# A change to a kernel

A Trainium2 kernel in Tile for eight cores. Each change is traced through the code before it is run; then its result is given, and at the end why.

## The inputs

From the reference program:

~~~python
kernel_name = 'mk_adj_preln_d4_adj_r2_39b4b2'
~~~

The reference program's inputs, by name, type and shape, before any split over the cores:

~~~text
x: bfloat16 [2048, 256]
adj: bfloat16 [2048, 2048]
L0_gnn_Wks: bfloat16 [8, 256, 64]
L0_gnn_Wqs: bfloat16 [8, 256, 64]
L0_gnn_Wvs: bfloat16 [8, 256, 64]
L0_gnn_Wo: bfloat16 [8, 64, 256]
L1_gnn_W: bfloat16 [256, 256]
L1_gnn_b: bfloat16 [256]
L2_gnn_W1: bfloat16 [128, 256]
L2_gnn_b1: bfloat16 [128]
L2_gnn_W2: bfloat16 [256, 128]
L2_gnn_b2: bfloat16 [256]
L3_gnn_W_node: bfloat16 [256, 256]
L3_gnn_b_node: bfloat16 [256]
L3_gnn_K: bfloat16 [4, 256, 256]
L3_gnn_A_self: bfloat16 [4, 256]
L3_gnn_A_neigh: bfloat16 [4, 256]
~~~

## The kernel

This version passes the check below.

~~~python
import math
import concourse.bass as bass
import concourse.tile as tile
from concourse import mybir
BF = mybir.dt.bfloat16
F32 = mybir.dt.float32
ALU = mybir.AluOpType
ACTF = mybir.ActivationFunctionType
GROUPS = [list(range(8))]
EPS = 1e-5
def input_shard_spec():
    eight = ("core_a", "core_b", "hbm")
    return {"x": (eight, None), "adj": (eight, None)}
def kernel(tc: tile.TileContext, ins: dict, outs: list) -> None:
    nc = tc.nc
    x, adj, out = ins["x"], ins["adj"], outs[0]
    E = mybir.EngineType
    with (
        tc.sbuf_pool(name="const", bufs=1) as cp,
        tc.sbuf_pool(name="work", bufs=3) as wp,
        tc.psum_pool(name="ps_s", bufs=2) as ps_s,
        tc.psum_pool(name="ps_o", bufs=1) as ps_o,
        tc.psum_pool(name="ps_p", bufs=2) as ps_p,
        tc.psum_pool(name="ps_x", bufs=1) as ps_x,
        tc.manual_schedule(engines={E.PE, E.Activation, E.DVE, E.Pool, E.SP}),
    ):
        pid = nc.vector.partition_id()
        own = [nc.vector.snap(pid * 256 + t * 128, min_val=0, max_val=7 * 256 + 128) for t in range(2)]
        own2 = [nc.vector.snap(pid * 2 + t, min_val=0, max_val=15) for t in range(2)]
        nc.scalar.preload_act_table_set("natural_log_exp_and_others")
        xo = cp.tile([128, 2, 256], BF, name="xo")
        nc.sync.dma_start(out=xo[:], in_=x.rearrange("(t p) f -> p t f", p=128))
        wk = cp.tile([128, 2, 8, 64], BF, name="wk")
        wv = cp.tile([128, 2, 8, 64], BF, name="wv")
        wq = cp.tile([128, 2, 8, 64], BF, name="wq")
        def load_w(w, name, h0, h1):
            for t in range(2):
                nc.sync.dma_start(out=w[:, t, h0:h1, :], in_=ins[name][h0:h1, t * 128:(t + 1) * 128, :].rearrange("h p k -> p h k"))
        an = [cp.tile([128, 2048], BF, name=f"an{t}") for t in range(2)]
        load_w(wk, "L0_gnn_Wks", 0, 4)
        nc.sync.dma_start(out=an[0][:], in_=adj[0:128, :])
        load_w(wq, "L0_gnn_Wqs", 0, 4)
        load_w(wv, "L0_gnn_Wvs", 0, 4)
        nc.sync.dma_start(out=an[1][:], in_=adj[128:256, :])
        def late_loads():
            load_w(wk, "L0_gnn_Wks", 4, 8)
            load_w(wv, "L0_gnn_Wvs", 4, 8)
            load_w(wq, "L0_gnn_Wqs", 4, 8)
            nc.sync.dma_start(out=wo[:], in_=ins["L0_gnn_Wo"].rearrange("h k o -> (h k) o").rearrange("(g p) o -> p g o", p=128))
            nc.sync.dma_start(out=w1l[:], in_=ins["L1_gnn_W"].rearrange("(t p) o -> p t o", p=128))
            nc.sync.dma_start(out=b1l[:], in_=ins["L1_gnn_b"][None, :])
            nc.sync.dma_start(out=w2a[:], in_=ins["L2_gnn_W1"][:, :])
            nc.sync.dma_start(out=b2a[:], in_=ins["L2_gnn_b1"][:, None])
            nc.sync.dma_start(out=w2b[:], in_=ins["L2_gnn_W2"].rearrange("(t p) k -> p t k", p=128))
            nc.sync.dma_start(out=b2b[:], in_=ins["L2_gnn_b2"][None, :])
            nc.sync.dma_start(out=wn[:], in_=ins["L3_gnn_W_node"].rearrange("(t p) o -> p t o", p=128))
            nc.sync.dma_start(out=bn[:], in_=ins["L3_gnn_b_node"].rearrange("(t p) -> p t", p=128), allow_slow_non_contiguous=True)
            nc.sync.dma_start(out=k3[:], in_=ins["L3_gnn_K"].rearrange("h (t p) f -> p h t f", p=128))
        wo = cp.tile([128, 4, 256], BF, name="wo")
        w1l = cp.tile([128, 2, 256], BF, name="w1l")
        b1l = cp.tile([1, 256], BF, name="b1l")
        w2a = cp.tile([128, 256], BF, name="w2a")
        b2a = cp.tile([128, 1], BF, name="b2a")
        w2b = cp.tile([128, 2, 128], BF, name="w2b")
        b2b = cp.tile([1, 256], BF, name="b2b")
        wn = cp.tile([128, 2, 256], BF, name="wn")
        bn = cp.tile([128, 2], BF, name="bn")
        k3 = cp.tile([128, 4, 2, 256], BF, name="k3")
        idf = cp.tile([128, 128], F32, name="idf")
        ident = cp.tile([128, 128], BF, name="ident")
        idx = cp.tile([128, 128], BF, name="idx")
        ones = cp.tile([128, 128], BF, name="ones")
        epst = cp.tile([128, 1], F32, name="epst")
        nc.vector.memset(idf[:], 1.0)
        nc.gpsimd.affine_select(out=idf[:], in_=idf[:], pattern=[[-1, 128]], compare_op=ALU.is_equal, fill=0.0, base=0, channel_multiplier=1)
        nc.vector.memset(epst[:], EPS)
        nc.vector.memset(ones[:], 1.0)
        qbd = [cp.tile([128, 512], BF, name=f"qbd{g}") for g in range(4)]
        myk = [cp.tile([128, 256], BF, name=f"myk{g}") for g in range(4)]
        myv = cp.tile([128, 4, 2, 2, 65], BF, name="myv")
        nc.gpsimd.memset(myv[:, :, :, :, 64:65], 1.0)
        nc.gpsimd.memset(qbd[0][:], 0.0)
        pwarm = ps_s.tile([128, 2, 512], F32, tag="s", name="pwarm")
        def warm(n, pool=None):
            pz = pool.tile([128, 512], F32, tag="p", name="pwarm2")[:] if pool else pwarm[:, 0, :]
            for _ in range(n):
                nc.tensor.matmul(pz, lhsT=ones[:], rhs=qz[:], start=True, stop=True)
        qz = cp.tile([128, 512], BF, name="qz")
        nc.vector.memset(qz[:], 0.0)
        warm(7)
        evk = [cp.tile([128, 8, 256], BF, name=f"evk{g}") for g in range(4)]
        evv = [cp.tile([128, 8, 2, 2, 65], BF, name=f"evv{g}") for g in range(4)]
        class LayerNorm:
            def __init__(self, src, dst, factor=None, root=True):
                self.src, self.dst, self.factor, self.root = src, dst, factor, root
                self.st, self.mv, self.lv, self.rs = ([wp.tile([128, n], F32, tag=f"{c}{t}", name=f"{c}{t}") for t in range(2)] for c, n in (("st", 6), ("mv", 2), ("lv", 1), ("rs", 1)))
                self.rl = [wp.tile([128, 256], BF, tag=f"rl{t}", name=f"rl{t}") for t in range(2)]
            def stats(self, t):
                nc.vector.bn_stats(self.st[t][:], self.src(t))
                nc.vector.bn_aggr(self.mv[t][:], self.st[t][:])
            def deviation(self, t):
                if self.root:
                    nc.scalar.activation(self.rs[t][:], self.mv[t][:, 1:2], ACTF.Abs_reciprocal_sqrt, bias=epst[:])
                else:
                    nc.scalar.activation(self.lv[t][:], self.mv[t][:, 1:2], ACTF.Ln, bias=epst[:])
                    nc.scalar.activation(self.rs[t][:], self.lv[t][:], ACTF.Exp, scale=-0.5)
            def center(self, t):
                nc.vector.tensor_scalar(self.rl[t][:], self.src(t), self.mv[t][:, 0:1], 0.0, ALU.subtract, ALU.max)
            def scale(self, t):
                if self.factor is None:
                    nc.vector.tensor_scalar(self.dst(t), self.rl[t][:], self.rs[t][:], None, ALU.mult)
                else:
                    nc.vector.tensor_scalar(self.dst(t), self.rl[t][:], self.rs[t][:], self.factor(t), ALU.mult, ALU.mult)
        hno = cp.tile([128, 2, 256], BF, name="hno")
        hto = [cp.tile([128, 2, 128], BF, name=f"hto{t}") for t in range(2)]
        ln = LayerNorm(lambda t: xo[:, t, :], lambda t: hno[:, t, :], root=False)
        ln.stats(0)
        ln.deviation(0)
        ln.center(0)
        nc.vector.tensor_copy(ident[:], idf[:])
        ln.scale(0)
        ln.stats(1)
        ln.deviation(1)
        ln.center(1)
        def transpose_h(t):
            pt = ps_p.tile([128, 2, 128], BF, tag="p", name="pt")
            for f in range(2):
                nc.tensor.transpose(pt[:, f, :], hno[:, t, f * 128:(f + 1) * 128], ident[:])
            (nc.scalar.copy if t == 0 else nc.vector.tensor_copy)(hto[t][:], pt[:])
        transpose_h(0)
        warm(3)
        ln.scale(1)
        transpose_h(1)
        nc.vector.tensor_scalar(idx[:], idf[:], math.exp(0.01), None, ALU.mult)
        def project_k(g, copy):
            pk = ps_p.tile([128, 2, 128], F32, tag="p", name="pk")
            for t in range(2):
                for f in range(2):
                    nc.tensor.matmul(pk[:, t, :], lhsT=wk[:, f, 2 * g:2 * g + 2, :], rhs=hto[t][:, f, :], start=f == 0, stop=f == 1)
            copy(myk[g][:], pk[:].rearrange("p t i -> p (t i)"))
        def project_q(g, copy, pool=ps_p, tag="p"):
            pq = pool.tile([128, 2, 128], F32, tag=tag, name="pq")
            for t in range(2):
                for f in range(2):
                    nc.tensor.matmul(pq[:, t, :], lhsT=wq[:, f, 2 * g:2 * g + 2, :], rhs=hto[t][:, f, :], start=f == 0, stop=f == 1)
            for h in range(2):
                dst = qbd[g][h * 64:h * 64 + 64, :]
                dst = dst.rearrange("p (t h q) -> p t h q", t=2, h=2)[:, :, h, :] if g == 3 else dst.rearrange("p (h t q) -> p h t q", t=2, h=2)[:, h]
                copy(dst, pq[h * 64:h * 64 + 64])
        def project_v(g, copy):
            pv = ps_p.tile([128, 2, 2, 64], F32, tag="p", name="pv")
            for t in range(2):
                for f in range(2):
                    nc.tensor.matmul(pv[:, t], lhsT=hto[t][:, f, :], rhs=wv[:, f, 2 * g:2 * g + 2, :], start=f == 0, stop=f == 1)
            copy(myv[:, g, :, :, 0:64], pv[:])
        at = cp.tile([128, 16, 256], BF, name="at")
        am = [cp.tile([128, 4, 256], BF, name=f"am{c}") for c in range(4)]
        anb = [cp.tile([128, 128], BF, name=f"anb{t}") for t in range(2)]
        def self_loops(t):
            blk = an[t][:, bass.ds(own[t], 128)]
            nc.vector.tensor_copy(anb[t][:], blk)
            nc.vector.tensor_tensor(blk, anb[t][:], idx[:], ALU.max)
        st_pa = {}
        def adj_t(m):
            pool, tag = (ps_o, "o") if m == 0 else (ps_x, "x") if m % 4 else (ps_p, "p")
            pa = pool.tile([128, 2, 256], BF, tag=tag, name="pa")
            for j in range(2):
                for t in range(2):
                    nc.tensor.transpose(pa[:, j, t * 128:(t + 1) * 128], an[t][:, (m + j) * 128:(m + j + 1) * 128], ident[:])
            nc.vector.tensor_copy(am[m // 4][:, m % 4:m % 4 + 2, :], pa[:])
            nc.gpsimd.tensor_copy(at[:, m:m + 2, :], am[m // 4][:, m % 4:m % 4 + 2, :])
        def own_block():
            pa = ps_p.tile([128, 2, 128], BF, tag="p", name="pb")
            for t in range(2):
                nc.tensor.transpose(pa[:, t, :], anb[t][:], ident[:])
            for t in range(2):
                nc.vector.tensor_copy(at[:, bass.ds(own2[t], 1), t * 128:(t + 1) * 128], pa[:, t:t + 1, :])
        dg = cp.tile([128, 2], F32, name="dg")
        ri = cp.tile([128, 2], F32, name="ri")
        ide = cp.tile([128, 2], F32, name="ide")
        z = cp.tile([128, 2], F32, name="z")
        zb = cp.tile([128, 256], BF, name="zb")
        a3 = cp.tile([128, 16, 256], BF, name="a3")
        bb1 = cp.tile([128, 256], F32, name="bb1")
        w12 = cp.tile([128, 2, 256], BF, name="w12")
        b12 = cp.tile([128, 256], F32, name="b12")
        wnt = cp.tile([128, 2, 256], BF, name="wnt")
        w3 = cp.tile([128, 2, 256], BF, name="w3")
        b3 = cp.tile([128, 256], F32, name="b3")
        rsm = cp.tile([128, 2], F32, name="rsm")
        rnz = cp.tile([128, 2], F32, name="rnz")
        de = cp.tile([128, 2], F32, name="de")
        zd = cp.tile([128, 2, 128], BF, name="zd")
        w2bt = cp.tile([128, 256], BF, name="w2bt")
        b2r = cp.tile([128, 128], BF, name="b2r")
        bnr = cp.tile([128, 2, 128], BF, name="bnr")
        tri = cp.tile([128, 8, 256], BF, name="tri")
        trj = cp.tile([128, 16, 128], BF, name="trj")
        def row_sums(lvl):
            n = 8 >> lvl
            src = at if lvl == 0 else tri
            nc.gpsimd.tensor_tensor(tri[:, 0:n, :], src[:, 0:n, :], src[:, n:2 * n, :], ALU.add)
        def column_sums(lvl):
            n = 128 >> lvl
            src = at if lvl == 0 else trj
            nc.gpsimd.tensor_tensor(trj[:, :, 0:n], src[:, :, 0:n], src[:, :, n:2 * n], ALU.add)
        def degrees1():
            pd = ps_p.tile([128, 2], F32, tag="p", name="pd")
            for t in range(2):
                nc.tensor.matmul(pd[:, t:t + 1], lhsT=tri[:, 0, t * 128:(t + 1) * 128], rhs=ones[:, 0:1], start=t == 0, stop=True, skip_group_check=True)
            nc.vector.tensor_copy(dg[:], pd[:])
        def degrees2():
            nc.vector.tensor_scalar(rnz[:], dg[:], 1.0, 0.0, ALU.add, ALU.not_equal)
            nc.vector.tensor_scalar(rsm[:], dg[:], 1.0, 1e-30, ALU.add, ALU.max)
            nc.gpsimd.memset(ri[:], -0.5)
            nc.gpsimd.tensor_tensor(ri[:], rsm[:], ri[:], ALU.pow)
            nc.gpsimd.tensor_tensor(ri[:], ri[:], rnz[:], ALU.mult)
        def degrees3():
            nc.vector.tensor_scalar(z[:], dg[:], 0.0, None, ALU.is_equal)
            nc.vector.scalar_tensor_tensor(de[:], z[:], 2048.0, dg[:], ALU.mult, ALU.add)
            nc.vector.reciprocal(ide[:], de[:])
            for t in range(2):
                nc.vector.tensor_scalar(zd[:, t, :], ident[:], z[:, t:t + 1], None, ALU.mult)
        def degrees4():
            pz = ps_p.tile([128, 2, 128], F32, tag="p", name="pz")
            for t in range(2):
                nc.tensor.matmul(pz[:, t, :], lhsT=ones[:], rhs=zd[:, t, :], start=True, stop=True)
            nc.vector.tensor_copy(zb[:], pz[:].rearrange("p t i -> p (t i)"))
        def add_z(m0, m1):
            for m in range(m0, m1, 2):
                nc.gpsimd.tensor_tensor(a3[:, m:m + 2, :], at[:, m:m + 2, :], zb[:].unsqueeze(1).to_broadcast([128, 2, 256]), ALU.add)
        def weights1():
            pb = ps_p.tile([128, 256], F32, tag="p", name="pb1")
            nc.tensor.matmul(pb[:], lhsT=ones[0:1, :], rhs=b1l[:], start=True, stop=True)
            nc.scalar.copy(bb1[:], pb[:])
        def weights2a():
            pw = ps_p.tile([128, 256], BF, tag="p", name="pw")
            for t in range(2):
                nc.tensor.transpose(pw[:, t * 128:(t + 1) * 128], w2b[:, t, :], ident[:])
            nc.scalar.copy(w2bt[:], pw[:])
        def weights2b():
            pw2 = ps_p.tile([128, 2, 256], F32, tag="p", name="pw2")
            for f in range(2):
                nc.tensor.matmul(pw2[:, f, :], lhsT=w2a[:, f * 128:(f + 1) * 128], rhs=w2bt[:], start=True, stop=True)
            nc.scalar.copy(w12[:], pw2[:])
        def weights2c():
            pb2 = ps_p.tile([128, 256], F32, tag="p", name="pb2")
            nc.tensor.matmul(pb2[:], lhsT=b2r[:], rhs=w2bt[:], start=True, stop=False)
            nc.tensor.matmul(pb2[:], lhsT=ones[0:1, :], rhs=b2b[:], start=False, stop=True)
            nc.scalar.copy(b12[:], pb2[:])
        def weights3a():
            pwn = ps_s.tile([128, 2, 256], BF, tag="s", name="pwn")
            for t in range(2):
                for f in range(2):
                    nc.tensor.transpose(pwn[:, f, t * 128:(t + 1) * 128], wn[:, t, f * 128:(f + 1) * 128], ident[:])
            nc.scalar.copy(wnt[:], pwn[:])
        def weights3b(a):
            pw3 = ps_s.tile([128, 256], F32, tag="s", name="pw3")
            for h in range(4):
                for d in range(2):
                    nc.tensor.matmul(pw3[:], lhsT=wnt[:, d, a * 128:(a + 1) * 128], rhs=k3[:, h, d, :], start=h + d == 0, stop=h == 3 and d == 1)
            nc.scalar.mul(w3[:, a, :], pw3[:], 0.25)
        def weights3c():
            pb3 = ps_s.tile([128, 256], F32, tag="s", name="pb3")
            for h in range(4):
                for d in range(2):
                    nc.tensor.matmul(pb3[:], lhsT=bnr[:, d, :], rhs=k3[:, h, d, :], start=h + d == 0, stop=h == 3 and d == 1)
            nc.scalar.mul(b3[:], pb3[:], 0.25)
        st_e, st_s, st_po, st_on = {}, {}, {}, {}
        x1 = cp.tile([128, 2, 256], F32, name="x1")
        px = {}
        def scores(k):
            s = st_s[k] = ps_s.tile([128, 2, 512], F32, tag="s", name="s")
            if k < 24:
                g, c = divmod(k, 8)
                for i in range(2):
                    nc.tensor.matmul(s[:, i, :], lhsT=evk[g][:, c, i * 128:(i + 1) * 128], rhs=qbd[g][:], start=True, stop=True)
            else:
                t, c = divmod(k - 24, 4)
                for m in range(4):
                    nc.tensor.matmul(
                        s[:, m // 2, m % 2 * 256:m % 2 * 256 + 256], lhsT=evk[3][:, 2 * c + m // 2, m % 2 * 128:m % 2 * 128 + 128],
                        rhs=qbd[3][:, t * 256:t * 256 + 256], start=m % 2 == 0, stop=True, skip_group_check=True)
        def expo(k):
            e = st_e[k] = wp.tile([128, 1024], BF, tag="e", name="e", bufs=6)
            nc.scalar.activation(e[:], st_s.pop(k)[:].rearrange("p m q -> p (m q)"), ACTF.Exp, scale=0.125)
        def mask(k):
            e = st_e[k]
            if k < 24:
                e = e[:].rearrange("p (m h q) -> p m h q", m=2, h=2)
                a = am[k % 8 // 2][:, 2 * (k % 2):2 * (k % 2) + 2, :].unsqueeze(2).to_broadcast([128, 2, 2, 256])
            else:
                t, c = divmod(k - 24, 4)
                e = e[:].rearrange("p (m h q) -> p m h q", m=4, h=2)
                a = am[c][:, :, t * 128:t * 128 + 128].unsqueeze(2).to_broadcast([128, 4, 2, 128])
            nc.vector.tensor_tensor(e, e, a, ALU.mult)
        def values(k):
            if k < 24:
                g, c = divmod(k, 8)
                if c == 0:
                    st_po[g] = ps_o.tile([128, 2, 2, 65], F32, tag="o", name="po")
                po, e = st_po[g], st_e.pop(k)[:].rearrange("p (m h q) -> p m h q", m=2, h=2)
                for i in range(2):
                    for t in range(2):
                        for hh in range(2):
                            nc.tensor.matmul(
                                po[:, t, hh, :], lhsT=e[:, i, hh, t * 128:(t + 1) * 128], rhs=evv[g][:, c, i, hh, :],
                                start=c + i + t + hh == 0, stop=c == 7 and i == 1, skip_group_check=True)
            else:
                t, c = divmod(k - 24, 4)
                if c == 0:
                    st_po[3 + t] = ps_o.tile([128, 2, 65], F32, tag="o", name="po")
                po, e = st_po[3 + t], st_e.pop(k)[:].rearrange("p (m h q) -> p m h q", m=4, h=2)
                for m in range(4):
                    for hh in range(2):
                        nc.tensor.matmul(
                            po[:, hh, :], lhsT=e[:, m, hh, :], rhs=evv[3][:, 2 * c + m // 2, m % 2, hh, :],
                            start=c + m + hh == 0, stop=c == 3 and m == 3, skip_group_check=True)
        def normalize(g):
            po = st_po.pop(g)
            if g < 3:
                po = po[:].rearrange("p t h k -> p (t h) k")
            else:
                po = po[:]
            n = 4 if g < 3 else 2
            rec = rec_all[:, 4 * g:4 * g + 4] if g < 3 else rec_all[:, 6 + 2 * g:8 + 2 * g]
            on = st_on[g] = wp.tile([128, n, 64], BF, tag="on", name="on")
            nc.vector.reciprocal(rec, po[:, :, 64])
            nc.vector.tensor_tensor(on[:], po[:, :, 0:64], rec.unsqueeze(2).to_broadcast([128, n, 64]), ALU.mult)
        st_ot = {}
        rec_all = cp.tile([128, 16], F32, name="rec_all")
        okc = cp.tile([128, 16], F32, name="okc")
        okf = cp.tile([128, 16], BF, name="okf")
        okn = cp.tile([128, 1], BF, name="okn")
        oki = cp.tile([1, 1], mybir.dt.int32, name="oki")
        def safe_sums():
            nc.vector.tensor_scalar(okc[:], rec_all[:], 1e-18, 1e25, ALU.max, ALU.min)
            nc.vector.scalar_tensor_tensor(okf[:], okc[:], 1.0, rec_all[:], ALU.mult, ALU.is_equal, accum_out=okn[:])
            pk = ps_o.tile([1, 1], F32, tag="o", name="pok")
            nc.tensor.matmul(pk[:], lhsT=okn[:], rhs=ones[:, 0:1], start=True, stop=True)
            nc.scalar.copy(oki[:], pk[:])
        def exact_attention():
            bias = cp.tile([128, 2048], F32, name="xbias")
            sc = cp.tile([128, 2048], F32, name="xsc")
            pr = cp.tile([128, 2048], BF, name="xpr")
            prt = cp.tile([128, 16, 128], BF, name="xprt")
            mx = cp.tile([128, 1], F32, name="xmx")
            xrec = cp.tile([128, 1], F32, name="xrec")
            xon = cp.tile([128, 4, 2, 64], BF, name="xon")
            xot = cp.tile([128, 4, 128], BF, name="xot")
            for t in range(2):
                nc.vector.tensor_scalar(bias[:], an[t][:], 0.0, 1.0, ALU.not_equal, ALU.subtract)
                nc.vector.tensor_scalar(bias[:], bias[:], 1e16, None, ALU.mult)
                diag = bias[:, bass.ds(own[t], 128)]
                nc.vector.scalar_tensor_tensor(diag, idf[:], 0.01, diag, ALU.mult, ALU.add)
                for g in range(4):
                    for hh in range(2):
                        c0 = t * 256 + hh * 128 if g == 3 else hh * 256 + t * 128
                        for j in range(2):
                            s = ps_s.tile([128, 2, 512], F32, tag="s", name="xs")
                            for i in range(2):
                                c = 4 * j + 2 * i
                                nc.tensor.matmul(s[:, i, :], lhsT=qbd[g][:, c0:c0 + 128], rhs=evk[g][:, c:c + 2, :], start=True, stop=True)
                            nc.vector.scalar_tensor_tensor(
                                sc[:, j * 1024:j * 1024 + 1024], s[:].rearrange("p m q -> p (m q)"), 0.125, bias[:, j * 1024:j * 1024 + 1024], ALU.mult, ALU.add)
                        nc.vector.tensor_reduce(mx[:], sc[:], mybir.AxisListType.X, ALU.max)
                        nc.vector.tensor_scalar(mx[:], mx[:], -1.0, None, ALU.mult)
                        nc.scalar.activation(pr[:], sc[:], ACTF.Exp, bias=mx[:])
                        for j in range(2):
                            pp = ps_p.tile([128, 8, 128], BF, tag="p", name="xpp")
                            for i in range(8):
                                m = 8 * j + i
                                nc.tensor.transpose(pp[:, i, :], pr[:, m * 128:m * 128 + 128], ident[:])
                            nc.vector.tensor_copy(prt[:, 8 * j:8 * j + 8, :], pp[:])
                        po = ps_o.tile([128, 65], F32, tag="o", name="xpo")
                        for m in range(16):
                            nc.tensor.matmul(po[:], lhsT=prt[:, m, :], rhs=evv[g][:, m // 2, m % 2, hh, :], start=m == 0, stop=m == 15)
                        nc.vector.reciprocal(xrec[:], po[:, 64:65])
                        nc.vector.tensor_scalar(xon[:, g, hh, :], po[:, 0:64], xrec[:], None, ALU.mult)
                pt = ps_p.tile([128, 4, 128], BF, tag="p", name="xpt")
                for g in range(4):
                    nc.tensor.transpose(pt[:, g, :], xon[:, g].rearrange("p a b -> p (a b)"), ident[:])
                nc.vector.tensor_copy(xot[:], pt[:])
                nc.tensor.matmul(px[0][:, t, :], lhsT=ident[:], rhs=xo[:, t, :], start=t == 0, stop=False, skip_group_check=True)
                for g in range(4):
                    nc.tensor.matmul(px[0][:, t, :], lhsT=xot[:, g, :], rhs=wo[:, g, :], start=False, stop=g == 3, skip_group_check=True)
            nc.scalar.preload_act_table_set("abs_reciprocal_sqrt_and_small")
            ln.stats(0)
            ln.deviation(0)
            ln.center(0)
            ln.scale(0)
        def transpose_o(g):
            on = st_on.pop(g)
            n = 2 if g < 3 else 1
            pt = ps_p.tile([128, n, 128], BF, tag="p", name="pot")
            ot = st_ot[g] = wp.tile([128, n, 128], BF, tag="ot", name="ot")
            for i in range(n):
                nc.tensor.transpose(pt[:, i, :], on[:, 2 * i:2 * i + 2].rearrange("p a b -> p (a b)"), ident[:])
            nc.vector.tensor_copy(ot[:], pt[:])
        def project_o(g):
            ot = st_ot.pop(g)
            if g == 0:
                px[0] = ps_x.tile([128, 2, 256], F32, tag="x", name="px0")
                for t in range(2):
                    nc.tensor.matmul(px[0][:, t, :], lhsT=ident[:], rhs=xo[:, t, :], start=t == 0, stop=False, skip_group_check=True)
            for i, t in enumerate(range(2) if g < 3 else [g - 3]):
                nc.tensor.matmul(px[0][:, t, :], lhsT=ot[:, i, :], rhs=wo[:, min(g, 3), :], start=False, stop=g >= 3, skip_group_check=True)
        cc = tc.collective(replica_groups=GROUPS, shared_outs=[e[:] for e in evk + evv], sems=8)
        cc0 = cc
        cc = cc0.__enter__()
        incs = {}
        def send_k(g):
            incs[2 * g] = cc.remote_dma_broadcast_einops(evk[g][:], myk[g][:], remote_sem=cc.sems[2 * g], repeat="R p f -> S p R f")
        def send_v(g):
            incs[2 * g + 1] = cc.remote_dma_broadcast_einops(
                evv[g][:].rearrange("p r t h k -> p r (t h k)"), myv[:, g].rearrange("p t h k -> p (t h k)"),
                remote_sem=cc.sems[2 * g + 1], repeat="R p f -> S p R f")
        def receive(n, dst):
            cc.wait_inc(cc.sems[n], incs[n], acquire=[dst[:]])
        def next_k(g):
            project_k(g, nc.vector.tensor_copy)
            send_k(g)
        def next_v(g):
            project_v(g, nc.vector.tensor_copy)
            send_v(g)
        self_loops(0)
        project_k(0, nc.vector.tensor_copy)
        send_k(0)
        project_q(0, nc.scalar.copy, ps_x, "x")
        project_v(0, nc.scalar.copy)
        send_v(0)
        for g in range(1, 4):
            nc.gpsimd.memset(qbd[g][:], 0.0)
        next_k(1)
        project_v(1, nc.scalar.copy)
        send_v(1)
        nc.vector.memset(wk[0:1, 0, 4, 0:1], 0.0)
        late_loads()
        self_loops(1)
        adj_t(0)
        project_q(1, nc.scalar.copy)
        adj_t(2)
        def unit(f, *a):
            return lambda: f(*a)
        side = {
            **{i - 1: unit(adj_t, 2 * i) for i in range(2, 8)},
            7: own_block,
            8: unit(next_k, 2), 9: unit(next_v, 2), 11: unit(project_q, 2, nc.vector.tensor_copy),
            13: unit(next_k, 3), 14: unit(next_v, 3), 16: unit(project_q, 3, nc.vector.tensor_copy),
            20: degrees1, 21: degrees2,
        }
        pool_side = {**{7 + i: unit(row_sums, i) for i in range(4)}, **{11 + i: unit(column_sums, i) for i in range(8)}}
        receive(0, evk[0])
        scores(0)
        scores(1)
        receive(1, evv[0])
        def values_at(v):
            if v < 8:
                return v + (3, 3, 3, 3, 3, 2, 2, 2)[v]
            if v < 24:
                return v + (4, 3, 3, 2, 2, 2, 2, 2)[v % 8]
            return v + (3, 2, 2, 1, 2, 1, 1, 1)[v - 24]
        ln = LayerNorm(lambda t: px[0][:, t, :], lambda t: mine[0][t][:, 0:256])
        W = [265, 256, 256]
        ev = [[cp.tile([128, 8, W[l]], BF, name=f"ev{l}{t}") for t in range(2)] for l in range(3)]
        mine = [[cp.tile([128, W[l]], BF, name=f"mine{l}{t}") for t in range(2)] for l in range(3)]
        fin = [cp.tile([128, 8, 256], BF, name=f"fin{t}") for t in range(2)]
        def extras():
            nc.gpsimd.tensor_copy(b2r[:], b2a[:].to_broadcast([128, 128]))
            nc.gpsimd.tensor_copy(bnr[:], bn[:].unsqueeze(2).to_broadcast([128, 2, 128]))
            for t in range(2):
                nc.gpsimd.tensor_copy(mine[0][t][:, 256:257], ri[:, t:t + 1])
                nc.gpsimd.tensor_copy(mine[0][t][:, 257:265], trj[:, t * 8:t * 8 + 8, 0])
        side[22] = extras
        for k in range(32):
            expo(k)
            if k + 2 < 32:
                if (k + 2) % 8 == 0:
                    receive(2 * ((k + 2) // 8), evk[(k + 2) // 8])
                    receive(2 * ((k + 2) // 8) + 1, evv[(k + 2) // 8])
                scores(k + 2)
            mask(k)
            for v in range(32):
                if values_at(v) == k:
                    values(v)
            for g in range(3):
                if k == 8 * g + 9:
                    normalize(g)
                elif k == 8 * g + (11 if g < 2 else 10):
                    transpose_o(g)
                elif k == 8 * g + (12 if g < 2 else 11):
                    project_o(g)
            if k == 28:
                normalize(3)
            elif k == 29:
                transpose_o(3)
            elif k == 30:
                project_o(3)
            if k in side:
                side[k]()
            if k in pool_side:
                pool_side[k]()
        nc.scalar.preload_act_table_set("abs_reciprocal_sqrt_and_small")
        ln.stats(0)
        ln.center(0)
        weights1()
        weights2a()
        ln.deviation(0)
        values(31)
        ln.scale(0)
        normalize(4)
        weights2b()
        transpose_o(4)
        safe_sums()
        weights2c()
        project_o(4)
        safe = nc.values_load(oki[0:1, 0:1], engines=[E.PE, E.Activation, E.DVE], min_val=0, max_val=2048)
        with tc.If(safe < 2048, preferred_fallthrough_block=False):
            exact_attention()
        ln.stats(1)
        ln.deviation(1)
        ln.center(1)
        ln.scale(1)
        nc.vector.tensor_copy(x1[:], px[0][:])
        cc0.__exit__(None, None, None)
        call = cp.tile([128, 16], F32, name="call")
        icd = cp.tile([128, 2], F32, name="icd")
        rdc = cp.tile([128, 2], F32, name="rdc")
        ci = cp.tile([128, 2], F32, name="ci")
        xs = [x1] + [cp.tile([128, 2, 256], BF if l == 2 else F32, name=f"xn{l}") for l in range(3)]
        def exchange(dst, src, before=lambda t: None):
            with tc.collective(replica_groups=GROUPS, shared_outs=[d[:] for d in dst], sems=2) as cc:
                incs = []
                for t in range(2):
                    before(t)
                    incs.append(cc.remote_dma_broadcast_einops(dst[t][:], src(t), remote_sem=cc.sems[t], repeat="R p f -> S p R f"))
                for t in range(2):
                    cc.wait_inc(cc.sems[t], incs[t], acquire=[dst[t][:]])
        exchange(ev[0], lambda t: mine[0][t][:])
        for l in range(3):
            am_l = a3 if l == 2 else at
            xc, xn = xs[l], xs[l + 1]
            xb = cp.tile([128, 2, 256], F32, name=f"xb{l}")
            if l == 0:
                warm(2, ps_p)
                degrees3()
            elif l == 1:
                nc.vector.tensor_tensor(ci[:], pc[:], ri[:], ALU.add)
                nc.vector.tensor_tensor(ci[:], ci[:], ri[:], ALU.mult)
                add_z(8, 16)
                for i in range(2):
                    nc.vector.scalar_tensor_tensor(xb[:, i, :], b12[:], ci[:, i:i + 1], xc[:, i, :], ALU.mult, ALU.add)
            else:
                weights3c()
            pf = [
                [ps_s.tile([128, 128], F32, tag="s", name="pf") for f in range(2)],
                [ps_x.tile([128, 128], F32, tag="x", name="pf"), ps_o.tile([128, 128], F32, tag="o", name="pf")]]
            if l == 1:
                for i in range(2):
                    for f in range(2):
                        nc.tensor.matmul(pf[i][f][:], lhsT=mine[l][i][:, f * 128:(f + 1) * 128], rhs=ident[:], start=True, stop=False, skip_group_check=True)
            def aggregate(t, i, f):
                for r in range(8):
                    nc.tensor.matmul(
                        pf[i][f][:], lhsT=ev[l][t][:, r, f * 128:(f + 1) * 128], rhs=am_l[:, 2 * r + t, i * 128:(i + 1) * 128],
                        start=t + r == 0 and l != 1, stop=t == 1 and r == 7, skip_group_check=True)
            ah = [[wp.tile([128, 128], BF, tag=f"ah{i}{f}", name="ah") for f in range(2)] for i in range(2)]
            py = {}
            w = (w1l, w12, w3)[l]
            def project(i, f):
                if f == 0:
                    py[i] = ps_p.tile([128, 256], F32, tag="p", name="py")
                nc.tensor.matmul(py[i][:], lhsT=ah[i][f][:], rhs=w[:, f, :], start=f == 0, stop=f == 1)
            for i in range(2):
                for f in range(2):
                    aggregate(0, i, f)
            if l == 0:
                for h in range(2):
                    nc.vector.tensor_reduce(call[:, h * 8:h * 8 + 8], ev[l][h][:, :, 257:265].rearrange("p r c -> p c r"), mybir.AxisListType.X, ALU.add)
                nc.vector.reciprocal(icd[:], call[:, bass.ds(own2[0], 2)])
                nc.vector.tensor_tensor(rdc[:], dg[:], icd[:], ALU.mult)
                for i in range(2):
                    nc.vector.scalar_tensor_tensor(xb[:, i, :], bb1[:], rdc[:, i:i + 1], xc[:, i, :], ALU.mult, ALU.add)
                degrees4()
                add_z(0, 8)
            aggregate(1, 0, 0)
            nc.vector.tensor_copy(ah[0][0][:], pf[0][0][:])
            aggregate(1, 0, 1)
            nc.scalar.copy(ah[0][1][:], pf[0][1][:])
            aggregate(1, 1, 0)
            project(0, 0)
            project(0, 1)
            nc.vector.tensor_copy(ah[1][0][:], pf[1][0][:])
            aggregate(1, 1, 1)
            nc.scalar.copy(ah[1][1][:], pf[1][1][:])
            project(1, 0)
            project(1, 1)
            if l == 0:
                pc = ps_o.tile([128, 2], F32, tag="o", name="pc")
                for t in range(2):
                    for m in range(16):
                        nc.tensor.matmul(pc[:, t:t + 1], lhsT=at[:, m, t * 128:(t + 1) * 128], rhs=ev[l][m % 2][:, m // 2, 256:257], start=m == 0, stop=m == 15, skip_group_check=True)
            def new_x(t):
                if l < 2:
                    nc.vector.scalar_tensor_tensor(xn[:, t, :], py[t][:], (icd, ri)[l][:, t:t + 1], xb[:, t, :], ALU.mult, ALU.add)
                else:
                    nc.vector.scalar_tensor_tensor(xb[:, t, :], py[t][:], ide[:, t:t + 1], b3[:], ALU.mult, ALU.add)
                    nc.vector.scalar_tensor_tensor(xn[:, t, :], xb[:, t, :], 0.0, xc[:, t, :], ALU.max, ALU.add)
            if l == 2:
                exchange(fin, lambda t: xn[:, t, :], new_x)
                break
            ln = LayerNorm(lambda t: xn[:, t, :], lambda t: mine[l + 1][t][:], (lambda t: ri[:, t:t + 1]) if l == 0 else None)
            def normalized(t):
                if t == 0:
                    new_x(0)
                    ln.stats(0)
                    ln.deviation(0)
                    ln.center(0)
                    ln.scale(0)
                    if l == 0:
                        weights3a()
                    new_x(1)
                    ln.stats(1)
                    ln.deviation(1)
                    ln.center(1)
                    weights3b(l)
                    ln.scale(1)
            exchange(ev[l + 1], lambda t: mine[l + 1][t][:], normalized)
        outr = out.rearrange("(r t p) f -> t p r f", p=128, t=2)
        for t in range(2):
            nc.sync.dma_start(out=outr[t], in_=fin[t][:])
~~~

## The check

Each version is built for the chip and then run in the instruction-level simulator with its race detector on. The run must end, and the outputs must be finite and agree with the reference within bounds. A version can fail by a data race, a semaphore race, a deadlock, NaN or inf, wrong values, a read of memory that it has not written, or a refusal by the build. The simulator fills memory that was never written with NaN and refuses most reads of bytes that still belong to an earlier tile. Tile gives a tile its slot at its first write; tiles of one tag take their slots in the order in which the code first writes them, while other ready work may be reordered; a deadlock over slots is found when the kernel is built.

## Change 1, to the kernel above

~~~diff
--- before.py
+++ after.py
@@ -332,11 +332,15 @@
         okc = cp.tile([128, 16], F32, name="okc")
         okf = cp.tile([128, 16], BF, name="okf")
         okn = cp.tile([128, 1], BF, name="okn")
+        okt = cp.tile([128, 1], F32, name="okt")
         oki = cp.tile([1, 1], mybir.dt.int32, name="oki")
         def safe_sums():
             nc.vector.tensor_scalar(okc[:], rec_all[:], 1e-18, 1e25, ALU.max, ALU.min)
-            nc.vector.scalar_tensor_tensor(okf[:], okc[:], 1.0, rec_all[:], ALU.mult, ALU.is_equal, accum_out=okn[:])
-            pk = ps_o.tile([1, 1], F32, tag="o", name="pok")
+            nc.vector.scalar_tensor_tensor(okf[:], okc[:], 1.0, rec_all[:], ALU.mult, ALU.is_equal, accum_out=mine[0][1][:, 265:266])
+        def all_safe_sums():
+            nc.vector.tensor_reduce(okt[:], ev[0][1][:, :, 265:266].rearrange("p r c -> p c r"), mybir.AxisListType.X, ALU.add)
+            nc.vector.tensor_copy(okn[:], okt[:])
+            pk = ps_p.tile([1, 1], F32, tag="p", name="pok")
             nc.tensor.matmul(pk[:], lhsT=okn[:], rhs=ones[:, 0:1], start=True, stop=True)
             nc.scalar.copy(oki[:], pk[:])
         def exact_attention():
@@ -348,6 +352,7 @@
             xrec = cp.tile([128, 1], F32, name="xrec")
             xon = cp.tile([128, 4, 2, 64], BF, name="xon")
             xot = cp.tile([128, 4, 128], BF, name="xot")
+            pxx = ps_x.tile([128, 2, 256], F32, tag="x", name="xpx")
             for t in range(2):
                 nc.vector.tensor_scalar(bias[:], an[t][:], 0.0, 1.0, ALU.not_equal, ALU.subtract)
                 nc.vector.tensor_scalar(bias[:], bias[:], 1e16, None, ALU.mult)
@@ -381,14 +386,17 @@
                 for g in range(4):
                     nc.tensor.transpose(pt[:, g, :], xon[:, g].rearrange("p a b -> p (a b)"), ident[:])
                 nc.vector.tensor_copy(xot[:], pt[:])
-                nc.tensor.matmul(px[0][:, t, :], lhsT=ident[:], rhs=xo[:, t, :], start=t == 0, stop=False, skip_group_check=True)
+                nc.tensor.matmul(pxx[:, t, :], lhsT=ident[:], rhs=xo[:, t, :], start=t == 0, stop=False, skip_group_check=True)
                 for g in range(4):
-                    nc.tensor.matmul(px[0][:, t, :], lhsT=xot[:, g, :], rhs=wo[:, g, :], start=False, stop=g == 3, skip_group_check=True)
+                    nc.tensor.matmul(pxx[:, t, :], lhsT=xot[:, g, :], rhs=wo[:, g, :], start=False, stop=g == 3, skip_group_check=True)
             nc.scalar.preload_act_table_set("abs_reciprocal_sqrt_and_small")
-            ln.stats(0)
-            ln.deviation(0)
-            ln.center(0)
-            ln.scale(0)
+            xln = LayerNorm(lambda t: pxx[:, t, :], lambda t: mine[0][t][:, 0:256])
+            for t in range(2):
+                xln.stats(t)
+                xln.deviation(t)
+                xln.center(t)
+                xln.scale(t)
+            nc.vector.tensor_copy(x1[:], pxx[:])
         def transpose_o(g):
             on = st_on.pop(g)
             n = 2 if g < 3 else 1
@@ -461,13 +469,14 @@
                 return v + (4, 3, 3, 2, 2, 2, 2, 2)[v % 8]
             return v + (3, 2, 2, 1, 2, 1, 1, 1)[v - 24]
         ln = LayerNorm(lambda t: px[0][:, t, :], lambda t: mine[0][t][:, 0:256])
-        W = [265, 256, 256]
+        W = [266, 256, 256]
         ev = [[cp.tile([128, 8, W[l]], BF, name=f"ev{l}{t}") for t in range(2)] for l in range(3)]
         mine = [[cp.tile([128, W[l]], BF, name=f"mine{l}{t}") for t in range(2)] for l in range(3)]
         fin = [cp.tile([128, 8, 256], BF, name=f"fin{t}") for t in range(2)]
         def extras():
             nc.gpsimd.tensor_copy(b2r[:], b2a[:].to_broadcast([128, 128]))
             nc.gpsimd.tensor_copy(bnr[:], bn[:].unsqueeze(2).to_broadcast([128, 2, 128]))
+            nc.gpsimd.memset(mine[0][0][:, 265:266], 0.0)
             for t in range(2):
                 nc.gpsimd.tensor_copy(mine[0][t][:, 256:257], ri[:, t:t + 1])
                 nc.gpsimd.tensor_copy(mine[0][t][:, 257:265], trj[:, t * 8:t * 8 + 8, 0])
@@ -514,9 +523,6 @@
         safe_sums()
         weights2c()
         project_o(4)
-        safe = nc.values_load(oki[0:1, 0:1], engines=[E.PE, E.Activation, E.DVE], min_val=0, max_val=2048)
-        with tc.If(safe < 2048, preferred_fallthrough_block=False):
-            exact_attention()
         ln.stats(1)
         ln.deviation(1)
         ln.center(1)
@@ -536,96 +542,111 @@
                     incs.append(cc.remote_dma_broadcast_einops(dst[t][:], src(t), remote_sem=cc.sems[t], repeat="R p f -> S p R f"))
                 for t in range(2):
                     cc.wait_inc(cc.sems[t], incs[t], acquire=[dst[t][:]])
-        exchange(ev[0], lambda t: mine[0][t][:])
-        for l in range(3):
-            am_l = a3 if l == 2 else at
-            xc, xn = xs[l], xs[l + 1]
-            xb = cp.tile([128, 2, 256], F32, name=f"xb{l}")
-            if l == 0:
-                warm(2, ps_p)
-                degrees3()
-            elif l == 1:
-                nc.vector.tensor_tensor(ci[:], pc[:], ri[:], ALU.add)
-                nc.vector.tensor_tensor(ci[:], ci[:], ri[:], ALU.mult)
-                add_z(8, 16)
-                for i in range(2):
-                    nc.vector.scalar_tensor_tensor(xb[:, i, :], b12[:], ci[:, i:i + 1], xc[:, i, :], ALU.mult, ALU.add)
-            else:
-                weights3c()
-            pf = [
-                [ps_s.tile([128, 128], F32, tag="s", name="pf") for f in range(2)],
-                [ps_x.tile([128, 128], F32, tag="x", name="pf"), ps_o.tile([128, 128], F32, tag="o", name="pf")]]
-            if l == 1:
+        xbs = [cp.tile([128, 2, 256], F32, name=f"xb{l}") for l in range(3)]
+        def layers(first):
+            pcs = {}
+            exchange(ev[0], lambda t: mine[0][t][:])
+            for l in range(3):
+                am_l = a3 if l == 2 else at
+                xc, xn = xs[l], xs[l + 1]
+                xb = xbs[l]
+                if l == 0 and first:
+                    warm(2, ps_p)
+                    degrees3()
+                elif l == 1:
+                    nc.vector.tensor_tensor(ci[:], pcs[0][:], ri[:], ALU.add)
+                    nc.vector.tensor_tensor(ci[:], ci[:], ri[:], ALU.mult)
+                    if first:
+                        add_z(8, 16)
+                    for i in range(2):
+                        nc.vector.scalar_tensor_tensor(xb[:, i, :], b12[:], ci[:, i:i + 1], xc[:, i, :], ALU.mult, ALU.add)
+                elif first:
+                    weights3c()
+                pf = [
+                    [ps_s.tile([128, 128], F32, tag="s", name="pf") for f in range(2)],
+                    [ps_x.tile([128, 128], F32, tag="x", name="pf"), ps_o.tile([128, 128], F32, tag="o", name="pf")]]
+                if l == 1:
+                    for i in range(2):
+                        for f in range(2):
+                            nc.tensor.matmul(pf[i][f][:], lhsT=mine[l][i][:, f * 128:(f + 1) * 128], rhs=ident[:], start=True, stop=False, skip_group_check=True)
+                def aggregate(t, i, f):
+                    for r in range(8):
+                        nc.tensor.matmul(
+                            pf[i][f][:], lhsT=ev[l][t][:, r, f * 128:(f + 1) * 128], rhs=am_l[:, 2 * r + t, i * 128:(i + 1) * 128],
+                            start=t + r == 0 and l != 1, stop=t == 1 and r == 7, skip_group_check=True)
+                ah = [[wp.tile([128, 128], BF, tag=f"ah{i}{f}", name="ah") for f in range(2)] for i in range(2)]
+                py = {}
+                w = (w1l, w12, w3)[l]
+                def project(i, f):
+                    if f == 0:
+                        py[i] = ps_p.tile([128, 256], F32, tag="p", name="py")
+                    nc.tensor.matmul(py[i][:], lhsT=ah[i][f][:], rhs=w[:, f, :], start=f == 0, stop=f == 1)
                 for i in range(2):
                     for f in range(2):
-                        nc.tensor.matmul(pf[i][f][:], lhsT=mine[l][i][:, f * 128:(f + 1) * 128], rhs=ident[:], start=True, stop=False, skip_group_check=True)
-            def aggregate(t, i, f):
-                for r in range(8):
-                    nc.tensor.matmul(
-                        pf[i][f][:], lhsT=ev[l][t][:, r, f * 128:(f + 1) * 128], rhs=am_l[:, 2 * r + t, i * 128:(i + 1) * 128],
-                        start=t + r == 0 and l != 1, stop=t == 1 and r == 7, skip_group_check=True)
-            ah = [[wp.tile([128, 128], BF, tag=f"ah{i}{f}", name="ah") for f in range(2)] for i in range(2)]
-            py = {}
-            w = (w1l, w12, w3)[l]
-            def project(i, f):
-                if f == 0:
-                    py[i] = ps_p.tile([128, 256], F32, tag="p", name="py")
-                nc.tensor.matmul(py[i][:], lhsT=ah[i][f][:], rhs=w[:, f, :], start=f == 0, stop=f == 1)
-            for i in range(2):
-                for f in range(2):
-                    aggregate(0, i, f)
-            if l == 0:
-                for h in range(2):
-                    nc.vector.tensor_reduce(call[:, h * 8:h * 8 + 8], ev[l][h][:, :, 257:265].rearrange("p r c -> p c r"), mybir.AxisListType.X, ALU.add)
-                nc.vector.reciprocal(icd[:], call[:, bass.ds(own2[0], 2)])
-                nc.vector.tensor_tensor(rdc[:], dg[:], icd[:], ALU.mult)
-                for i in range(2):
-                    nc.vector.scalar_tensor_tensor(xb[:, i, :], bb1[:], rdc[:, i:i + 1], xc[:, i, :], ALU.mult, ALU.add)
-                degrees4()
-                add_z(0, 8)
-            aggregate(1, 0, 0)
-            nc.vector.tensor_copy(ah[0][0][:], pf[0][0][:])
-            aggregate(1, 0, 1)
-            nc.scalar.copy(ah[0][1][:], pf[0][1][:])
-            aggregate(1, 1, 0)
-            project(0, 0)
-            project(0, 1)
-            nc.vector.tensor_copy(ah[1][0][:], pf[1][0][:])
-            aggregate(1, 1, 1)
-            nc.scalar.copy(ah[1][1][:], pf[1][1][:])
-            project(1, 0)
-            project(1, 1)
-            if l == 0:
-                pc = ps_o.tile([128, 2], F32, tag="o", name="pc")
-                for t in range(2):
-                    for m in range(16):
-                        nc.tensor.matmul(pc[:, t:t + 1], lhsT=at[:, m, t * 128:(t + 1) * 128], rhs=ev[l][m % 2][:, m // 2, 256:257], start=m == 0, stop=m == 15, skip_group_check=True)
-            def new_x(t):
-                if l < 2:
-                    nc.vector.scalar_tensor_tensor(xn[:, t, :], py[t][:], (icd, ri)[l][:, t:t + 1], xb[:, t, :], ALU.mult, ALU.add)
-                else:
-                    nc.vector.scalar_tensor_tensor(xb[:, t, :], py[t][:], ide[:, t:t + 1], b3[:], ALU.mult, ALU.add)
-                    nc.vector.scalar_tensor_tensor(xn[:, t, :], xb[:, t, :], 0.0, xc[:, t, :], ALU.max, ALU.add)
-            if l == 2:
-                exchange(fin, lambda t: xn[:, t, :], new_x)
-                break
-            ln = LayerNorm(lambda t: xn[:, t, :], lambda t: mine[l + 1][t][:], (lambda t: ri[:, t:t + 1]) if l == 0 else None)
-            def normalized(t):
-                if t == 0:
-                    new_x(0)
-                    ln.stats(0)
-                    ln.deviation(0)
-                    ln.center(0)
-                    ln.scale(0)
-                    if l == 0:
-                        weights3a()
-                    new_x(1)
-                    ln.stats(1)
-                    ln.deviation(1)
-                    ln.center(1)
-                    weights3b(l)
-                    ln.scale(1)
-            exchange(ev[l + 1], lambda t: mine[l + 1][t][:], normalized)
+                        aggregate(0, i, f)
+                if l == 0:
+                    for h in range(2):
+                        nc.vector.tensor_reduce(call[:, h * 8:h * 8 + 8], ev[l][h][:, :, 257:265].rearrange("p r c -> p c r"), mybir.AxisListType.X, ALU.add)
+                    nc.vector.reciprocal(icd[:], call[:, bass.ds(own2[0], 2)])
+                    nc.vector.tensor_tensor(rdc[:], dg[:], icd[:], ALU.mult)
+                    for i in range(2):
+                        nc.vector.scalar_tensor_tensor(xb[:, i, :], bb1[:], rdc[:, i:i + 1], xc[:, i, :], ALU.mult, ALU.add)
+                    if first:
+                        degrees4()
+                        add_z(0, 8)
+                aggregate(1, 0, 0)
+                nc.vector.tensor_copy(ah[0][0][:], pf[0][0][:])
+                aggregate(1, 0, 1)
+                nc.scalar.copy(ah[0][1][:], pf[0][1][:])
+                aggregate(1, 1, 0)
+                project(0, 0)
+                project(0, 1)
+                nc.vector.tensor_copy(ah[1][0][:], pf[1][0][:])
+                aggregate(1, 1, 1)
+                nc.scalar.copy(ah[1][1][:], pf[1][1][:])
+                project(1, 0)
+                project(1, 1)
+                if l == 0:
+                    pc = pcs[0] = ps_o.tile([128, 2], F32, tag="o", name="pc")
+                    for t in range(2):
+                        for m in range(16):
+                            nc.tensor.matmul(pc[:, t:t + 1], lhsT=at[:, m, t * 128:(t + 1) * 128], rhs=ev[l][m % 2][:, m // 2, 256:257], start=m == 0, stop=m == 15, skip_group_check=True)
+                def new_x(t):
+                    if l < 2:
+                        nc.vector.scalar_tensor_tensor(xn[:, t, :], py[t][:], (icd, ri)[l][:, t:t + 1], xb[:, t, :], ALU.mult, ALU.add)
+                    else:
+                        nc.vector.scalar_tensor_tensor(xb[:, t, :], py[t][:], ide[:, t:t + 1], b3[:], ALU.mult, ALU.add)
+                        nc.vector.scalar_tensor_tensor(xn[:, t, :], xb[:, t, :], 0.0, xc[:, t, :], ALU.max, ALU.add)
+                if l == 2:
+                    exchange(fin, lambda t: xn[:, t, :], new_x)
+                    return
+                ln = LayerNorm(lambda t: xn[:, t, :], lambda t: mine[l + 1][t][:], (lambda t: ri[:, t:t + 1]) if l == 0 else None)
+                def normalized(t):
+                    if t == 0:
+                        new_x(0)
+                        ln.stats(0)
+                        ln.deviation(0)
+                        ln.center(0)
+                        ln.scale(0)
+                        if l == 0 and first:
+                            all_safe_sums()
+                            weights3a()
+                        new_x(1)
+                        ln.stats(1)
+                        ln.deviation(1)
+                        ln.center(1)
+                        if first:
+                            weights3b(l)
+                        ln.scale(1)
+                exchange(ev[l + 1], lambda t: mine[l + 1][t][:], normalized)
         outr = out.rearrange("(r t p) f -> t p r f", p=128, t=2)
-        for t in range(2):
-            nc.sync.dma_start(out=outr[t], in_=fin[t][:])
+        def store(engine):
+            for t in range(2):
+                engine.dma_start(out=outr[t], in_=fin[t][:])
+        layers(True)
+        safe = nc.values_load(oki[0:1, 0:1], engines=[E.PE, E.Activation, E.DVE, E.Pool, E.SP], min_val=0, max_val=16384)
+        store(nc.sync)
+        with tc.If(safe < 16384):
+            exact_attention()
+            layers(False)
+            store(nc.scalar)
~~~

### Trace

1. Hunks in order.
- `okt` [128,1] F32 is new. `safe_sums` now sends `accum_out` to `mine[0][1][:, 265:266]`. New `all_safe_sums` reads `ev[0][1][:, :, 265:266]`, writes `okt`, `okn`, a PSUM tile `pok` (tag "p" instead of "o") and `oki`.
- `exact_attention` gets `pxx` (tag "x") in place of `px[0]`, a new `xln` with its own work tiles, and a write of `x1`.
- `W[0]` goes from 265 to 266. `extras` memsets `mine[0][0][:, 265:266]`.
- The early `values_load` and `tc.If` are removed.
- The layer loop becomes `layers(first)`; the `xb` tiles move out to `xbs`; `pc` is kept in `pcs`.
- The tail runs `layers(True)`, loads `safe` on five engines, stores, then conditionally runs `exact_attention()`, `layers(False)` and `store(nc.scalar)`.

2. Is column 265 fully written before it is sent? `mine[0][0]` columns: 0–255 by `ln.scale(0)`, 256 by the `ri` copy, 257–264 by `trj`, 265 by the Pool memset in `extras` at k=22. `mine[0][1]`: 0–255 by `ln.scale(1)`, 256–264 by `extras`, 265 by the accumulator in `safe_sums`, called before `project_o(4)`. Both precede `exchange(ev[0], ...)`. Each of the 266 columns has a writer, so the broadcast carries no NaN.

3. Is every name bound at the call? `safe_sums` names `mine`, which is assigned before the k loop; `safe_sums()` is called after that loop. `all_safe_sums` runs inside `layers`, after `ev` exists. `exact_attention` names `x1`, `mine`, `LayerNorm`, all bound earlier. In `layers`, `ln` is assigned and therefore local; its closure `normalized` uses that local. The outer `ln.stats(1)` is outside `layers` and uses the kernel's own. No unbound name appears.

4. The count. `rec_all` has 16 columns: groups 0–2 fill 0–11, g=3 gives 12–13, g=4 gives 14–15. A safe partition yields 16, exact in bf16. The reduce over r=0..7 gives 128 in F32, and the copy to BF `okn` is exact. The matmul over 128 partitions gives 128·128 = 16384, matching `safe < 16384` and `max_val=16384`. The reduce output is F32, so it is not a low-precision accumulation, and the bf16 `accum_out` is the same dtype as the old `okn`. `rearrange("p r c -> p c r")` with c=1 leaves [128,1,8], reduced to one per partition.

5. Slots of tag "p" (two). At l=0, first pass: `pwarm2`, `pz` of `degrees4`, then `py[0]`, `py[1]`, then `pok`. `pok` needs the slot of `py[0]`, whose last reader is `new_x(0)` on DVE, written before `all_safe_sums()`. `py[1]` still waits for `new_x(1)`, in the other slot. Then `py[0]` of l=1 takes the slot of `py[1]`, free after `new_x(1)`, and `py[1]` takes that of `pok`, free after `nc.scalar.copy(oki[:], pk[:])`. No slot depends on a later reader.

6. Could the in-order queues form a cycle there? DVE: `new_x(0)`, stats, center, scale, reduce, `okn` copy, `new_x(1)`. The PE matmul for `pok` waits for `okn`; ACT copies `oki`, then `wnt`, then `deviation(1)`. DVE waits for ACT only at `scale(1)`, later than the `okn` copy. The chain runs DVE to PE to ACT to DVE, forward only.

7. Tag "o" (one slot): formerly `po` of g=4, `pok`, the `xpo` tiles of `exact_attention`, then `pf`. Now `po`, then `pf[1][1]`. `po` is last read by `normalize(4)`, long before. `pc` follows `pf[1][1]` at l=0, and is read through `pcs[0]` at the start of l=1 before the next `pf[1][1]` is written. That holds in both passes, because `pcs` is fresh per call.

8. Did the removed If carry a needed wait? It put PE, ACT and DVE behind `oki`. What follows, `ln.stats(1)`, reads `px[0]` after `project_o(4)`; that is an ordinary tile dependency and Tile issues the semaphore for it. `cc0.__exit__` now comes before `exact_attention` reads `evk`/`evv`. All eight receives lie in the straight line, and these const tiles have one slot each with no later tenant; `aggregate` likewise reads `ev` after its collective closed.

9. Skips under `first=False`: `degrees3`, `degrees4`, `add_z`, `weights3a/b/c` and `warm`, besides `all_safe_sums`. The results `ide`, `zb`, `a3`, `w3`, `b3` live in const tiles and do not depend on attention. `xb`, `ci`, `icd`, `rdc`, the `mine` parts and `xs` are recomputed, and `mine[0]` columns 256–265 remain. `weights3b(l)` runs for l=0 and 1 in the first pass, filling both halves of `w3`.

10. Can the branch differ between cores? The old test was per core, and a collective under it would hang if cores disagreed. Now `ev[0][1]` holds all eight contributions, including a core's own, and the sum is an exact integer; each core obtains the same `safe`. The engines used inside, including Pool and SP, are in the `values_load` list. All take the same side.

11. Overwrites in the branch: `fin` is read by `store(nc.sync)`, then written remotely by the second `exchange(fin, ...)`; `out` is written twice. The Trainium skill states that DMAs on different queues are unordered, so a completion wait is needed. `fin` is a declared `shared_outs` tile, and the second store reads data that arrives only after that collective begins, which must follow the local reads of `fin`. Each core's second store thus comes after its own first store has read `fin`; the wait for landing is Tile's. How the builder treats a collective within `tc.If` is not printed, so no verdict rests on it.

12. `pxx` in tag "x": the previous holder is `pf[1][0]` of l=2, released by its copy to `ah`. `layers(False)` takes the slot after `x1` is copied from `pxx`. `xln` takes work slots with three buffers per tag, and earlier holders have finished reads. `layers` creates no const tile, so calling it twice does not grow SBUF; before padding, growth is `okt` plus 2 bytes × 8 × 2 for `ev` and 4 for `mine`.

13. Weighing. No certain fault emerged. The riskiest new access is the set of collectives under a run-time branch; the line that closes divergence is the reduction over `ev[0][1][:, :, 265:266]`, identical on every core. The remaining doubt is builder handling of collectives and work slots in the conditional block. A pass is expected.

Verdict before the run: it passes the check (chance of passing: 71 in 100).

### Result

The version passed the check.

## Why change 1 passed

A near version deadlocked:

~~~text
concourse.bass_interp.DeadlockException: Deadlock detected!
Tile pf_1057 (needed by I-1079, InstMatmult from kernel.py::572) is waiting for a slot of tag 'x' of pool 'ps_x' (bufs=1); all of that tag's slots are held by px0_611.
If the tiles on a line above must be live at the same time, raise bufs= for their tag or give some of them another tag.
Core 0, ins I-1080, InstMatmult from kernel.py::572 deadlocked waiting for instruction I-1079, InstMatmult from kernel.py::572 to start in instruction I-1080
Core 0, ins I-1081, InstMatmult from kernel.py::572 deadlocked waiting for instruction I-1080, InstMatmult from kernel.py::572 to start in instruction I-1081
[cut]
~~~

From that version to this one (the hunks that bear on the fault; 2 others are left out):

~~~diff
--- before.py
+++ after.py
@@ -353,4 +353,5 @@
             xon = cp.tile([128, 4, 2, 64], BF, name="xon")
             xot = cp.tile([128, 4, 128], BF, name="xot")
+            pxx = ps_x.tile([128, 2, 256], F32, tag="x", name="xpx")
             for t in range(2):
                 nc.vector.tensor_scalar(bias[:], an[t][:], 0.0, 1.0, ALU.not_equal, ALU.subtract)
@@ -386,9 +387,9 @@
                     nc.tensor.transpose(pt[:, g, :], xon[:, g].rearrange("p a b -> p (a b)"), ident[:])
                 nc.vector.tensor_copy(xot[:], pt[:])
-                nc.tensor.matmul(px[0][:, t, :], lhsT=ident[:], rhs=xo[:, t, :], start=t == 0, stop=False, skip_group_check=True)
+                nc.tensor.matmul(pxx[:, t, :], lhsT=ident[:], rhs=xo[:, t, :], start=t == 0, stop=False, skip_group_check=True)
                 for g in range(4):
-                    nc.tensor.matmul(px[0][:, t, :], lhsT=xot[:, g, :], rhs=wo[:, g, :], start=False, stop=g == 3, skip_group_check=True)
+                    nc.tensor.matmul(pxx[:, t, :], lhsT=xot[:, g, :], rhs=wo[:, g, :], start=False, stop=g == 3, skip_group_check=True)
             nc.scalar.preload_act_table_set("abs_reciprocal_sqrt_and_small")
-            xln = LayerNorm(lambda t: px[0][:, t, :], lambda t: mine[0][t][:, 0:256])
+            xln = LayerNorm(lambda t: pxx[:, t, :], lambda t: mine[0][t][:, 0:256])
             for t in range(2):
                 xln.stats(t)
@@ -396,5 +397,5 @@
                 xln.center(t)
                 xln.scale(t)
-            nc.vector.tensor_copy(x1[:], px[0][:])
+            nc.vector.tensor_copy(x1[:], pxx[:])
         def transpose_o(g):
             on = st_on.pop(g)
~~~

The easiest place to break was tag "x" of `ps_x`, which has `bufs=1`. The change moves `exact_attention()` after `layers(True)`, and `layers` writes `ps_x.tile([128, 128], F32, tag="x", name="pf")` in every pass.

The rule, shown by the message: a tile keeps its slot until its last accessor, and with `bufs=1` a later tile of the same tag waits for that release.

Here `px[0]` has its last access at `nc.vector.tensor_copy(x1[:], px[0][:])`, before `layers(True)`. The conditional recomputation takes a fresh tile, `pxx = ps_x.tile([128, 2, 256], F32, tag="x", name="xpx")`, and its matmuls, `xln` and the copy into `x1` all name `pxx`. Each tenant therefore ends before the next: `px[0]`, three `pf`, `pxx`, three `pf`.

In the near version those lines named `px[0]`, so its last access lay in the branch, after the first `layers`. The message reports that cycle: `pf_1057`, needed by I-1079, waits while the only slot is held by `px0_611`, whose release comes after the code needing `pf`.

In the kernel before the change the `px[0]` form was safe because the `tc.If` stood before the layer loop.

On a chip. No chip run of this version is shown, and a pass in the simulator leaves that open.

The trace in hindsight. The forecast was right. Step 12 decided it: it found `pxx` preceded by the last `pf[1][0]` and freed by the copy into `x1`.

One sentence of step 6 is false: DVE does not wait for ACT only at `scale(1)`, since `ln.scale(0)` also reads `rs`, which ACT writes in `deviation(0)`. That wait comes before the `oki` copy in both queues, so step 6's conclusion stands.

The trace is incomplete at the real risk. Step 12 starts at `pxx` and never names the last reader of `px[0]` before the first `pf`, though `x1`'s copy from `px[0]` closes it. Step 13 ranked the conditional collectives higher.

Steps 11 and 13 left builder handling of those collectives open, and step 11's ordering of the two `fin` uses rested on unprinted collective entry behaviour. The pass settles that the build accepts them. Whether the check took the branch is not shown, so the print does not establish that the arm ran.

To carry over. When a conditional block is moved after code that shares its single-slot PSUM tag, list the last access of every earlier tile of that tag, counting accesses inside the moved block. If the block still names an old tile, that tile keeps the slot through all the code between.
